# A change to a kernel

A Trainium2 kernel in Tile. Each change is traced through the code before it is run; then its result is given, and at the end why.

## The inputs

From the reference program:

~~~python
kernel_name = 'mk_xattn_ffn_d2_seqx_r8_87b434'
~~~

The reference program's inputs, by name, type and shape:

~~~text
x: float32 [32, 64, 512]
ctx_4096: float32 [32, 64, 512]
L0_xattn_Wq: float32 [512, 4096]
L0_xattn_bq: float32 [4096]
L0_xattn_Wkv: float32 [512, 2048]
L0_xattn_bkv: float32 [2048]
L0_xattn_Wo: float32 [4096, 512]
L0_xattn_bo: float32 [512]
L0_ffn_gate_w: float32 [512, 8]
L0_ffn_up_w: float32 [512, 1024]
L0_ffn_down_w: float32 [1024, 512]
L0_ffn_fc1_w: float32 [512, 256]
L0_ffn_fc2_w: float32 [256, 512]
L0_ffn_expert_w: float32 [256, 256]
L0_ffn_ln_gamma: float32 [512]
L0_ffn_ln_beta: float32 [512]
L1_xattn_wq: float32 [512, 512]
L1_xattn_wk: float32 [128, 512]
L1_xattn_wv: float32 [128, 512]
L1_xattn_wo: float32 [512, 512]
L1_xattn_ln_w: float32 [512]
L1_ffn_W_gate: float32 [512, 8]
L1_ffn_b_gate: float32 [8]
L1_ffn_W_e: float32 [8, 512, 512]
L1_ffn_b_e: float32 [8, 512]
~~~

## The kernel

This version passes the check below.

~~~python
import math
from contextlib import ExitStack
import concourse.bass as bass
import concourse.tile as tile
from concourse import mybir
from concourse.masks import make_identity
from concourse._compat import with_exitstack
F32 = mybir.dt.float32
AF = mybir.ActivationFunctionType
ALU = mybir.AluOpType
AX = mybir.AxisListType
PSUM = bass.MemoryType.PSUM
P = 128
T = 2048
HID = 512
KT = HID // P
CH = 512
NC = T // CH
TT = CH // P
NG = 8
NE = 8
EPS = 1e-5
@with_exitstack
def layers(ctx: ExitStack, tc: tile.TileContext, a: dict, out: bass.AP):
    nc = tc.nc
    const = ctx.enter_context(tc.tile_pool(name="const", bufs=1))
    xpool = ctx.enter_context(tc.tile_pool(name="xres", bufs=1))
    fpool = ctx.enter_context(tc.tile_pool(name="featT", bufs=NC))
    wpool = ctx.enter_context(tc.tile_pool(name="weights", bufs=2))
    work = ctx.enter_context(tc.tile_pool(name="work", bufs=2))
    small = ctx.enter_context(tc.tile_pool(name="small", bufs=4))
    psum = ctx.enter_context(tc.tile_pool(name="psum", bufs=2, space=PSUM))
    def t8(name):
        return work.tile([P, 4, 512], F32, tag="t8", name=name, bufs=4)
    def t4(name):
        return work.tile([P, 2, 512], F32, tag="t4", name=name, bufs=4)
    def t2(name):
        return work.tile([P, 512], F32, tag="t2", name=name, bufs=5)
    def ps_mm(name):
        return psum.tile([P, 512], F32, tag="mm", name=name, bufs=4)
    def ps_sc(name):
        return psum.tile([P, 512], F32, tag="sc", name=name, bufs=2)
    def ps_tr(name):
        return psum.tile([P, 512], F32, tag="tr", name=name, bufs=2)
    def accumulate(ps, pairs):
        for i, (lhsT, rhs) in enumerate(pairs):
            nc.tensor.matmul(ps, lhsT, rhs, start=(i == 0), stop=(i == len(pairs) - 1))
    def slot(name):
        return wpool.tile([P, 5120], F32, tag="w", name=name)
    def rows(ap):
        return ap.rearrange("(k p) n -> p k n", p=P)
    def part(w, at, k, n):
        return w[:, at : at + k * n].rearrange("p (k n) -> p k n", k=k)
    def load_attn0(g):
        w = slot(f"w_a{g}")
        wq, wk = part(w, 0, KT, 512), part(w, 2048, KT, P)
        wv, wo = part(w, 2560, KT, P), part(w, 3072, 4, HID)
        nc.sync.dma_start(wk, rows(a["Wkv"][:, g * P : (g + 1) * P]))
        nc.sync.dma_start(wq, rows(a["Wq"][:, g * 512 : (g + 1) * 512]))
        nc.sync.dma_start(wv, rows(a["Wkv"][:, (NG + g) * P : (NG + g + 1) * P]))
        nc.sync.dma_start(wo, rows(a["Wo"][g * 512 : (g + 1) * 512, :]))
        return wq, wk, wv, wo
    def load_up():
        w = slot("w_up")
        up, fc1 = part(w, 0, KT, 1024), part(w, 4096, KT, 256)
        nc.sync.dma_start(up, rows(a["up_w"]))
        nc.sync.dma_start(fc1, rows(a["fc1_w"]))
        return up, fc1
    def load_down():
        w = slot("w_down")
        down, fc2 = part(w, 0, 8, HID), part(w, 4096, 2, HID)
        nc.sync.dma_start(down, rows(a["down_w"]))
        nc.sync.dma_start(fc2, rows(a["fc2_w"]))
        return down, fc2
    def load_attn1():
        w = slot("w_b")
        wq, wk = part(w, 0, KT, HID), part(w, 2048, KT, P)
        wv, wo = part(w, 2560, KT, P), part(w, 3072, 4, HID)
        nc.sync.dma_start(wk, rows(a["wk1"]))
        nc.sync.dma_start(wq, rows(a["wq1"]))
        nc.sync.dma_start(wv, rows(a["wv1"]))
        nc.sync.dma_start(wo, rows(a["wo1"]))
        return wq, wk, wv, wo
    def load_experts(e):
        w = slot(f"w_e{e}")
        res = []
        for i in range(2):
            we = part(w, i * 2048, KT, HID)
            be = w[:, 4096 + i * 512 : 4096 + (i + 1) * 512]
            nc.sync.dma_start(we, rows(a["W_e"][e + i]))
            nc.sync.dma_start(be, a["b_e"][e + i : e + i + 1, :].broadcast_to([P, HID]))
            res.append((we, be))
        return res
    xs, ctxT = [], []
    for c in range(NC):
        for t in range(TT):
            i = c * TT + t
            x = xpool.tile([P, HID], F32, tag=f"x{i}", name=f"x{i}")
            nc.sync.dma_start(x, a["x"][i * P : (i + 1) * P, :])
            xs.append(x)
        if c == 0:
            w_next = load_attn0(0)
        ct = xpool.tile([P, KT, CH], F32, tag=f"ctx{c}", name=f"ctx{c}")
        nc.sync.dma_start(ct, rows(a["ctxT"][:, c * CH : (c + 1) * CH]))
        ctxT.append(ct)
    def constant(name, shape, src):
        t = const.tile(shape, F32, tag=name, name=name)
        nc.gpsimd.dma_start(t, src)
        return t
    ident = const.tile([P, P], F32, tag="ident", name="ident")
    make_identity(nc, ident)
    bq = constant("bq", [P, 32], a["bqT"])
    bkv = constant("bkv", [P, 16], a["bkvT"])
    bo = constant("bo", [P, HID], a["bo"].broadcast_to([P, HID]))
    gate0 = constant("gate0", [P, KT, NE], rows(a["gate_w"]))
    expert_w = constant("expert_w", [P, 2, 256], rows(a["expert_w"]))
    gamma = constant("gamma", [P, HID], a["gamma"].broadcast_to([P, HID]))
    beta = constant("beta", [P, HID], a["beta"].broadcast_to([P, HID]))
    ln_w = constant("ln_w", [P, KT], a["ln_wT"])
    gate1 = constant("gate1", [P, KT, NE], rows(a["W_gate"]))
    b_gate = constant("b_gate", [P, NE], a["b_gate"].broadcast_to([P, NE]))
    head_mask = const.tile([P, NG], F32, tag="head_mask", name="head_mask")
    nc.gpsimd.memset(head_mask, 1.0)
    nc.gpsimd.affine_select(
        out=head_mask, in_=head_mask, compare_op=ALU.is_ge, fill=0.0,
        base=0, pattern=[[-16, NG]], channel_multiplier=1,
    )
    nc.gpsimd.affine_select(
        out=head_mask, in_=head_mask, compare_op=ALU.is_ge, fill=0.0,
        base=15, pattern=[[16, NG]], channel_multiplier=-1,
    )
    half_mask = const.tile([P, 2], F32, tag="half_mask", name="half_mask")
    nc.gpsimd.memset(half_mask, 0.0)
    nc.gpsimd.memset(half_mask[0:64, 0:1], 1.0)
    nc.gpsimd.memset(half_mask[64:128, 1:2], 1.0)
    earlier = const.tile([P, NE, NE], F32, tag="earlier", name="earlier")
    nc.gpsimd.memset(earlier, 1.0)
    nc.gpsimd.affine_select(
        out=earlier, in_=earlier, compare_op=ALU.is_gt, fill=0.0,
        base=0, pattern=[[1, NE], [-1, NE]], channel_multiplier=0,
    )
    def inv_sqrt(v, name):
        s = small.tile([P, TT], F32, tag="sqrt", name=f"sq_{name}")
        nc.scalar.activation(s, v, AF.Sqrt)
        y = small.tile([P, TT], F32, tag="rsqrt", name=f"rs_{name}")
        nc.vector.reciprocal(y, s)
        u = small.tile([P, TT], F32, tag="newton", name=f"nw_{name}")
        nc.vector.tensor_tensor(u, v, y, ALU.mult)
        nc.vector.tensor_tensor(u, u, y, ALU.mult)
        nc.vector.tensor_scalar(u, u, -0.5, 1.5, ALU.mult, ALU.add)
        nc.vector.tensor_tensor(y, y, u, ALU.mult)
        return y
    def row_stats(tiles, name):
        mv = small.tile([P, TT, 2], F32, tag="mv", name=f"mv_{name}")
        for t, x in enumerate(tiles):
            st = small.tile([P, 6], F32, tag="bnst", name=f"st_{name}_{t}")
            nc.vector.bn_stats(st, x)
            nc.vector.bn_aggr(mv[:, t, :], st)
        v = small.tile([P, TT], F32, tag="var", name=f"v_{name}")
        nc.vector.tensor_scalar(v, mv[:, :, 1], EPS, None, ALU.add)
        return mv, inv_sqrt(v, name)
    def normalized_T(c, name, rms_w=None):
        tiles = xs[c * TT : (c + 1) * TT]
        mv, rstd = row_stats(tiles, name)
        if rms_w is not None:
            ms = small.tile([P, TT], F32, tag="ms", name=f"ms_{name}")
            nc.vector.tensor_tensor(ms, mv[:, :, 1], rstd, ALU.mult)
            nc.vector.tensor_tensor(ms, ms, rstd, ALU.mult)
            nc.vector.tensor_scalar(ms, ms, EPS, None, ALU.add)
            r = inv_sqrt(ms, f"{name}r")
            nc.vector.tensor_tensor(rstd, rstd, r, ALU.mult)
        res = fpool.tile([P, KT, CH], F32, tag="featT", name=f"fT_{name}")
        for t, x in enumerate(tiles):
            h = t2(f"h_{name}_{t}")
            nc.vector.tensor_scalar(
                h, x, mv[:, t, 0:1], rstd[:, t : t + 1], ALU.subtract, ALU.mult
            )
            pt = ps_tr(f"pt_{name}_{t}").rearrange("p (k n) -> p k n", k=KT)
            for k in range(KT):
                nc.tensor.transpose(pt[:, k, :], h[:, k * P : (k + 1) * P], ident)
            dst = res[:, :, t * P : (t + 1) * P]
            if rms_w is None:
                nc.scalar.copy(dst, pt)
            else:
                nc.vector.tensor_tensor(
                    dst, pt, rms_w[:, :, None].broadcast_to([P, KT, P]), ALU.mult
                )
        return res
    def softmax(dst, ps, scale, name):
        d3 = dst.rearrange("p (g m) -> p g m", g=8)
        p3 = ps.rearrange("p (g m) -> p g m", g=8)
        mx = small.tile([P, 8], F32, tag="mx", name=f"mx_{name}")
        nc.vector.tensor_reduce(mx, p3, AX.X, ALU.max)
        nc.vector.tensor_tensor(d3, p3, mx[:, :, None].broadcast_to([P, 8, 64]), ALU.subtract)
        nc.scalar.activation(dst, dst, AF.Exp, scale=scale)
        sm = small.tile([P, 8], F32, tag="sm", name=f"sm_{name}")
        nc.vector.tensor_reduce(sm, d3, AX.X, ALU.add)
        rs = small.tile([P, 8], F32, tag="rs", name=f"rs_{name}")
        nc.vector.reciprocal(rs, sm)
        nc.vector.tensor_tensor(d3, d3, rs[:, :, None].broadcast_to([P, 8, 64]), ALU.mult)
    def q_heads(qT, h):
        v = qT.rearrange("p a (b n) -> p (a b) n", n=P)
        return v[:, (h // 2) * 8 : (h // 2) * 8 + 8, (h % 2) * 64 : (h % 2) * 64 + 64]
    def q_pair(qT, p, b):
        return qT.rearrange("p a (b n) -> p (a b) n", n=P)[:, p * 8 + b, :]
    def add_to_x(i, ps):
        nc.vector.tensor_tensor(xs[i], ps, xs[i], ALU.add)
    hT = []
    for c in range(NC):
        hT.append(normalized_T(c, f"a{c}"))
        for t in range(TT):
            x = xs[c * TT + t]
            nc.gpsimd.tensor_tensor(x, x, bo, ALU.add)
    def attn0_scores(g, c, w):
        wq, wk, wv, _ = w
        n = f"a{g}_{c}"
        pk = ps_mm(f"pk_{n}")
        accumulate(pk, [(wk[:, k, :], ctxT[c][:, k, :]) for k in range(KT)])
        kT = t2(f"kT_{n}")
        nc.scalar.activation(kT, pk, AF.Identity, bias=bkv[:, g : g + 1])
        qT = t8(f"qT_{n}")
        for h in range(4):
            pq = ps_mm(f"pq_{n}_{h}")
            accumulate(
                pq, [(wq[:, k, h * P : (h + 1) * P], hT[c][:, k, :]) for k in range(KT)]
            )
            nc.scalar.activation(
                q_heads(qT, h), pq.rearrange("p (b q) -> p b q", q=64),
                AF.Identity, bias=bq[:, 4 * g + h : 4 * g + h + 1],
            )
        pv = ps_mm(f"pv_{n}")
        for t in range(TT):
            s = slice(t * P, (t + 1) * P)
            accumulate(pv[:, s], [(ctxT[c][:, k, s], wv[:, k, :]) for k in range(KT)])
        v = t2(f"v_{n}")
        nc.vector.tensor_copy(v, pv)
        at = t4(f"at_{n}")
        for p in range(2):
            sc = ps_sc(f"sc_{n}_{p}")
            for b in range(8):
                s = slice(b * 64, (b + 1) * 64)
                nc.tensor.matmul(
                    sc[:, s], q_pair(qT, p, b), kT[:, s], start=True, stop=True
                )
            softmax(at[:, p, :], sc, 1.0 / math.sqrt(128), f"{n}_{p}")
        return v, at
    def attn0_out(g, c, w, v, at):
        wo = w[3]
        n = f"o{g}_{c}"
        atT = work.tile([P, TT, 2, P], F32, tag="t4", name=f"atT_{n}", bufs=4)
        for p in range(2):
            pt = ps_tr(f"pt_{n}_{p}").rearrange("p (t n) -> p t n", t=TT)
            for t in range(TT):
                nc.tensor.transpose(pt[:, t, :], at[:, p, t * P : (t + 1) * P], ident)
            nc.scalar.copy(atT[:, :, p, :], pt)
        oT = t8(f"oT_{n}")
        o5 = oT.rearrange("p h (t r q) -> p h t r q", t=TT, r=2)
        for u in range(2):
            po = [ps_mm(f"po_{n}_{u}_{r}") for r in range(2)]
            for i in range(2):
                t = 2 * u + i
                for r in range(2):
                    rr = slice(64 * r, 64 * r + 64)
                    nc.tensor.matmul(
                        po[r][:, i * 256 : (i + 1) * 256],
                        v[rr, t * P : (t + 1) * P],
                        atT[rr, t, :, :],
                        start=True,
                        stop=True,
                    )
            for r in range(2):
                p4 = po[r].rearrange("p (t h q) -> p t h q", t=2, h=4)
                for i in range(2):
                    nc.vector.tensor_scalar(
                        o5[:, :, 2 * u + i, r, :], p4[:, i, :, :],
                        bkv[:, NG + g : NG + g + 1], None, ALU.add,
                    )
        for t in range(TT):
            pp = ps_mm(f"pp_{n}_{t}")
            accumulate(
                pp, [(oT[:, h, t * P : (t + 1) * P], wo[:, h, :]) for h in range(4)]
            )
            add_to_x(c * TT + t, pp)
    pending = None
    for g in range(NG):
        w = w_next
        if g + 1 < NG:
            w_next = load_attn0(g + 1)
        for c in range(NC):
            scored = attn0_scores(g, c, w)
            if pending is not None:
                attn0_out(*pending)
            pending = (g, c, w, *scored)
    up, fc1 = load_up()
    attn0_out(*pending)
    down, fc2 = load_down()
    for c in range(NC):
        n = f"f{c}"
        fT = normalized_T(c, n)
        lg = ps_tr(f"lg_{n}")
        for t in range(TT):
            accumulate(
                lg[:, t * NE : (t + 1) * NE],
                [(fT[:, k, t * P : (t + 1) * P], gate0[:, k, :]) for k in range(KT)],
            )
        logits = small.tile([P, TT, NE], F32, tag="lg", name=f"lgs_{n}")
        nc.vector.tensor_copy(
            logits, lg[:, : TT * NE].rearrange("p (t e) -> p t e", t=TT)
        )
        top = small.tile([P, TT, NE], F32, tag="top", name=f"top_{n}")
        for t in range(TT):
            nc.vector.max(top[:, t, :], logits[:, t, :])
        rw = small.tile([P, TT], F32, tag="rw", name=f"rw_{n}")
        nc.vector.tensor_tensor(rw, top[:, :, 0], top[:, :, 1], ALU.add)
        xl = t4(f"xl_{n}")
        for m in range(2):
            pl = ps_mm(f"pl_{n}_{m}")
            accumulate(
                pl, [(fc1[:, k, m * P : (m + 1) * P], fT[:, k, :]) for k in range(KT)]
            )
            nc.scalar.copy(xl[:, m, :], pl)
        hs = [t8(f"hs_{n}_{i}") for i in range(2)]
        for i in range(8):
            ph = ps_mm(f"ph_{n}_{i}")
            accumulate(
                ph, [(up[:, k, i * P : (i + 1) * P], fT[:, k, :]) for k in range(KT)]
            )
            r = t2(f"r_{n}_{i}")
            nc.scalar.activation(r, ph, AF.Relu)
            nc.gpsimd.tensor_tensor(hs[i // 4][:, i % 4, :], r, r, ALU.mult)
        eo = t4(f"eo_{n}")
        for m in range(2):
            pe = ps_mm(f"pe_{n}_{m}")
            accumulate(
                pe, [(expert_w[:, l, m * P : (m + 1) * P], xl[:, l, :]) for l in range(2)]
            )
            nc.scalar.copy(eo[:, m, :], pe)
        s8 = t8(f"s_{n}")
        for t in range(TT):
            s = slice(t * P, (t + 1) * P)
            pr = ps_sc(f"pr_{n}_{t}")
            accumulate(pr, [(eo[:, l, s], fc2[:, l, :]) for l in range(2)])
            rt = t2(f"rt_{n}_{t}")
            nc.scalar.activation(rt, pr, AF.Copy, scale=rw[:, t : t + 1])
            pd = ps_mm(f"pd_{n}_{t}")
            accumulate(pd, [(hs[i // 4][:, i % 4, s], down[:, i, :]) for i in range(8)])
            nc.vector.tensor_tensor(s8[:, t, :], pd, rt, ALU.add)
        mv, rstd = row_stats([s8[:, t, :] for t in range(TT)], f"{n}o")
        for t in range(TT):
            y = s8[:, t, :]
            nc.vector.tensor_scalar(
                y, y, mv[:, t, 0:1], rstd[:, t : t + 1], ALU.subtract, ALU.mult
            )
            nc.gpsimd.tensor_tensor(y, y, gamma, ALU.mult)
            nc.gpsimd.tensor_tensor(y, y, beta, ALU.add)
            x = xs[c * TT + t]
            nc.gpsimd.tensor_tensor(x, x, y, ALU.add)
        if c == NC - 1:
            wq1, wk1, wv1, wo1 = load_attn1()
            experts = {0: load_experts(0)}
    def attn1_project(c):
        n = f"b{c}"
        rT = normalized_T(c, n, ln_w)
        pk = ps_mm(f"pk_{n}")
        accumulate(pk, [(wk1[:, k, :], ctxT[c][:, k, :]) for k in range(KT)])
        kT = t2(f"kT_{n}")
        nc.scalar.copy(kT, pk)
        vb = t8(f"vb_{n}").rearrange("p b (i n) -> p (b i) n", n=P)
        for u in range(2):
            pv = ps_mm(f"pv_{n}_{u}")
            for i in range(4):
                b = 4 * u + i
                for r in range(2):
                    accumulate(
                        pv[64 * r : 64 * r + 64, i * P : (i + 1) * P],
                        [
                            (ctxT[c][:, k, b * 64 : (b + 1) * 64], wv1[:, k, :])
                            for k in range(KT)
                        ],
                    )
            nc.vector.tensor_tensor(
                vb[:, 4 * u : 4 * u + 4, :].rearrange("p b (g h d) -> p (b g) h d", h=2, d=16),
                pv.rearrange("p (b h d) -> p b h d", h=2, d=16),
                half_mask[:, None, :, None].broadcast_to([P, 16, 2, 16]),
                ALU.mult,
            )
        qT = t8(f"qT_{n}")
        for j in range(4):
            pq = ps_mm(f"pq_{n}_{j}")
            accumulate(
                pq, [(wq1[:, k, j * P : (j + 1) * P], rT[:, k, :]) for k in range(KT)]
            )
            nc.scalar.copy(q_heads(qT, j), pq.rearrange("p (b q) -> p b q", q=64))
        oT = t8(f"oT_{n}")
        return kT, vb, qT, oT
    def attn1_scores(c, b, proj):
        kT, _, qT, _ = proj
        n = f"b{c}_{b}"
        s = slice(b * 64, (b + 1) * 64)
        kb = t2(f"kb_{n}")
        nc.gpsimd.tensor_tensor(
            kb.rearrange("p (g m) -> p g m", g=NG),
            kT[:, None, s].broadcast_to([P, NG, 64]),
            head_mask[:, :, None].broadcast_to([P, NG, 64]),
            ALU.mult,
        )
        at = t4(f"at_{n}")
        for p in range(2):
            sc = ps_sc(f"sc_{n}_{p}")
            nc.tensor.matmul(sc, q_pair(qT, p, b), kb, start=True, stop=True)
            softmax(at[:, p, :], sc, 0.25, f"{n}_{p}")
        return at
    def attn1_out(c, b, proj, at):
        _, vb, _, oT = proj
        n = f"v{c}_{b}"
        atT = work.tile([P, 4, 2, P], F32, tag="t4", name=f"atT_{n}", bufs=4)
        for p in range(2):
            pt = ps_tr(f"pt_{n}_{p}").rearrange("p (t n) -> p t n", t=4)
            for i in range(4):
                nc.tensor.transpose(pt[:, i, :], at[:, p, i * P : (i + 1) * P], ident)
            nc.scalar.copy(atT[:, :, p, :], pt)
        po = ps_mm(f"po_{n}")
        for i in range(4):
            nc.tensor.matmul(
                po[32 * i : 32 * i + 32, :256],
                vb[:, b, 32 * i : 32 * i + 32],
                atT[:, i, :, :],
                start=True,
                stop=True,
                tile_position=(0, 32 * i),
            )
        nc.vector.tensor_copy(
            oT[:, :, b * 64 : (b + 1) * 64],
            po[:, :256].rearrange("p (j q) -> p j q", j=4),
        )
        if b % 2 == 1:
            t = b // 2
            pp = ps_mm(f"pp_{n}")
            accumulate(
                pp, [(oT[:, j, t * P : (t + 1) * P], wo1[:, j, :]) for j in range(4)]
            )
            add_to_x(c * TT + t, pp)
    pending = None
    for c in range(NC):
        proj = attn1_project(c)
        for b in range(8):
            at = attn1_scores(c, b, proj)
            if pending is not None:
                attn1_out(*pending)
            pending = (c, b, proj, at)
    attn1_out(*pending)
    gT, keep = [], []
    for c in range(NC):
        n = f"e{c}"
        fT = normalized_T(c, n)
        gT.append(fT)
        lg = ps_tr(f"lg_{n}")
        for t in range(TT):
            accumulate(
                lg[:, t * NE : (t + 1) * NE],
                [(fT[:, k, t * P : (t + 1) * P], gate1[:, k, :]) for k in range(KT)],
            )
        logits = small.tile([P, TT, NE], F32, tag="lg", name=f"lgs_{n}")
        nc.vector.tensor_tensor(
            logits,
            lg[:, : TT * NE].rearrange("p (t e) -> p t e", t=TT),
            b_gate[:, None, :].broadcast_to([P, TT, NE]),
            ALU.add,
        )
        rank = small.tile([P, TT, NE], F32, tag="rank", name=f"rank_{n}")
        half = small.tile([P, TT, NE], F32, tag="keep", name=f"keep_{n}")
        for t in range(TT):
            other = logits[:, t, None, :].broadcast_to([P, NE, NE])
            own = logits[:, t, :, None].broadcast_to([P, NE, NE])
            same = small.tile([P, NE, NE], F32, tag="same", name=f"same_{n}_{t}", bufs=2)
            nc.vector.tensor_tensor(same, other, own, ALU.is_equal)
            nc.vector.tensor_tensor(same, same, earlier, ALU.mult)
            over = small.tile([P, NE, NE], F32, tag="over", name=f"over_{n}_{t}", bufs=2)
            nc.vector.tensor_tensor(over, other, own, ALU.is_gt)
            nc.vector.tensor_tensor(over, over, same, ALU.add)
            nc.vector.tensor_reduce(rank[:, t, :], over, AX.X, ALU.add)
        nc.vector.tensor_scalar(half, rank, 1.5, 0.5, ALU.is_lt, ALU.mult)
        keep.append(half)
    for e in range(NE):
        if e % 2 == 0 and e + 2 < NE:
            experts[e + 2] = load_experts(e + 2)
        we, be = experts[e - e % 2][e % 2]
        for i in range(NC * TT):
            c, t = divmod(i, TT)
            n = f"y{e}_{i}"
            py = ps_mm(f"p{n}")
            accumulate(
                py, [(gT[c][:, k, t * P : (t + 1) * P], we[:, k, :]) for k in range(KT)]
            )
            y = t2(n)
            nc.vector.tensor_tensor(y, py, be, ALU.add)
            nc.scalar.activation(y, y, AF.Relu, scale=keep[c][:, t, e : e + 1])
            nc.gpsimd.tensor_tensor(xs[i], xs[i], y, ALU.add)
            if e == NE - 1:
                nc.sync.dma_start(out[i * P : (i + 1) * P, :], xs[i])
def kernel(
    x, ctx_4096, L0_xattn_Wq, L0_xattn_bq, L0_xattn_Wkv, L0_xattn_bkv, L0_xattn_Wo,
    L0_xattn_bo, L0_ffn_gate_w, L0_ffn_up_w, L0_ffn_down_w, L0_ffn_fc1_w, L0_ffn_fc2_w,
    L0_ffn_expert_w, L0_ffn_ln_gamma, L0_ffn_ln_beta, L1_xattn_wq, L1_xattn_wk, L1_xattn_wv,
    L1_xattn_wo, L1_xattn_ln_w, L1_ffn_W_gate, L1_ffn_b_gate, L1_ffn_W_e, L1_ffn_b_e,
):
    import numpy as np
    import concourse.bacc as bacc
    from concourse.bass_utils import run_bass_kernel_spmd
    laid = {
        "x": x.reshape(T, HID),
        "ctxT": ctx_4096.reshape(T, HID).T,
        "Wq": L0_xattn_Wq,
        "bqT": L0_xattn_bq.reshape(32, P).T,
        "Wkv": L0_xattn_Wkv,
        "bkvT": L0_xattn_bkv.reshape(16, P).T,
        "Wo": L0_xattn_Wo,
        "bo": L0_xattn_bo.reshape(1, HID),
        "gate_w": L0_ffn_gate_w,
        "up_w": L0_ffn_up_w,
        "down_w": L0_ffn_down_w,
        "fc1_w": L0_ffn_fc1_w,
        "fc2_w": L0_ffn_fc2_w,
        "expert_w": L0_ffn_expert_w,
        "gamma": L0_ffn_ln_gamma.reshape(1, HID),
        "beta": L0_ffn_ln_beta.reshape(1, HID),
        "wq1": L1_xattn_wq.reshape(NG, 4, 16, HID).transpose(3, 1, 0, 2).reshape(HID, HID),
        "wk1": L1_xattn_wk.T,
        "wv1": L1_xattn_wv.T,
        "wo1": L1_xattn_wo.reshape(HID, NG, 4, 16).transpose(2, 1, 3, 0).reshape(HID, HID),
        "ln_wT": L1_xattn_ln_w.reshape(KT, P).T,
        "W_gate": L1_ffn_W_gate,
        "b_gate": L1_ffn_b_gate.reshape(1, NE),
        "W_e": L1_ffn_W_e,
        "b_e": L1_ffn_b_e,
    }
    nc = bacc.Bacc("TRN2", target_bir_lowering=False, num_devices=1)
    arrays, aps = {}, {}
    for name, v in laid.items():
        v = np.ascontiguousarray(v)
        arrays[f"in_{name}"] = v
        aps[name] = nc.dram_tensor(
            f"in_{name}", v.shape, mybir.dt.from_np(v.dtype), kind="ExternalInput"
        ).ap()
    out = nc.dram_tensor("out_0", (T, HID), F32, kind="ExternalOutput").ap()
    with tile.TileContext(nc) as tc:
        layers(tc, aps, out)
    r = run_bass_kernel_spmd(nc, [arrays], core_ids=[0])
    return r.results[0]["out_0"].reshape(x.shape)
~~~

## The check

Each version is built for the chip and then run in the instruction-level simulator with its race detector on. The run must end, and the outputs must be finite and agree with the reference within bounds. A version can fail by a data race, a semaphore race, a deadlock, NaN or inf, wrong values, a read of memory that it has not written, or a refusal by the build. The simulator fills memory that was never written with NaN and refuses most reads of bytes that still belong to an earlier tile. Tile gives a tile its slot at its first write; tiles of one tag take their slots in the order in which the code first writes them, while other ready work may be reordered; a deadlock over slots is found when the kernel is built.

## Change 1, to the kernel above

~~~diff
--- before.py
+++ after.py
@@ -6,6 +6,7 @@
 from concourse.masks import make_identity
 from concourse._compat import with_exitstack
 F32 = mybir.dt.float32
+I32 = mybir.dt.int32
 AF = mybir.ActivationFunctionType
 ALU = mybir.AluOpType
 AX = mybir.AxisListType
@@ -25,11 +26,12 @@
     nc = tc.nc
     const = ctx.enter_context(tc.tile_pool(name="const", bufs=1))
     xpool = ctx.enter_context(tc.tile_pool(name="xres", bufs=1))
-    fpool = ctx.enter_context(tc.tile_pool(name="featT", bufs=NC))
     wpool = ctx.enter_context(tc.tile_pool(name="weights", bufs=2))
     work = ctx.enter_context(tc.tile_pool(name="work", bufs=2))
     small = ctx.enter_context(tc.tile_pool(name="small", bufs=4))
     psum = ctx.enter_context(tc.tile_pool(name="psum", bufs=2, space=PSUM))
+    dram = ctx.enter_context(tc.tile_pool(name="dram", bufs=1, space=bass.MemoryType.DRAM))
+    arena = xpool.tile([P, NE, KT, HID], F32, tag="arena", name="arena")
     def t8(name):
         return work.tile([P, 4, 512], F32, tag="t8", name=name, bufs=4)
     def t4(name):
@@ -73,24 +75,20 @@
         nc.sync.dma_start(fc2, rows(a["fc2_w"]))
         return down, fc2
     def load_attn1():
-        w = slot("w_b")
-        wq, wk = part(w, 0, KT, HID), part(w, 2048, KT, P)
-        wv, wo = part(w, 2560, KT, P), part(w, 3072, 4, HID)
+        w, u = slot("w_b"), slot("w_bk")
+        wq, wo = part(w, 0, KT, HID), part(w, 2048, 4, HID)
+        vb = u[:, 0:4096].rearrange("p (b n) -> p b n", n=P)
+        kT = [w[:, 4096:4608], w[:, 4608:5120], u[:, 4096:4608], u[:, 4608:5120]]
+        wkv = t4("w_kv")
+        wk, wv = (wkv[:, i, :].rearrange("p (k n) -> p k n", k=KT) for i in range(2))
         nc.sync.dma_start(wk, rows(a["wk1"]))
+        nc.sync.dma_start(wv, rows(a["wv1"]))
         nc.sync.dma_start(wq, rows(a["wq1"]))
-        nc.sync.dma_start(wv, rows(a["wv1"]))
         nc.sync.dma_start(wo, rows(a["wo1"]))
-        return wq, wk, wv, wo
-    def load_experts(e):
-        w = slot(f"w_e{e}")
-        res = []
-        for i in range(2):
-            we = part(w, i * 2048, KT, HID)
-            be = w[:, 4096 + i * 512 : 4096 + (i + 1) * 512]
-            nc.sync.dma_start(we, rows(a["W_e"][e + i]))
-            nc.sync.dma_start(be, a["b_e"][e + i : e + i + 1, :].broadcast_to([P, HID]))
-            res.append((we, be))
-        return res
+        return wq, wk, wv, wo, kT, vb
+    def load_experts():
+        for e in range(NE):
+            nc.sync.dma_start(arena[:, e], rows(a["W_e"][e]))
     xs, ctxT = [], []
     for c in range(NC):
         for t in range(TT):
@@ -100,7 +98,7 @@
             xs.append(x)
         if c == 0:
             w_next = load_attn0(0)
-        ct = xpool.tile([P, KT, CH], F32, tag=f"ctx{c}", name=f"ctx{c}")
+        ct = arena[:, NC + c]
         nc.sync.dma_start(ct, rows(a["ctxT"][:, c * CH : (c + 1) * CH]))
         ctxT.append(ct)
     def constant(name, shape, src):
@@ -113,9 +111,6 @@
     bkv = constant("bkv", [P, 16], a["bkvT"])
     bo = constant("bo", [P, HID], a["bo"].broadcast_to([P, HID]))
     gate0 = constant("gate0", [P, KT, NE], rows(a["gate_w"]))
-    expert_w = constant("expert_w", [P, 2, 256], rows(a["expert_w"]))
-    gamma = constant("gamma", [P, HID], a["gamma"].broadcast_to([P, HID]))
-    beta = constant("beta", [P, HID], a["beta"].broadcast_to([P, HID]))
     ln_w = constant("ln_w", [P, KT], a["ln_wT"])
     gate1 = constant("gate1", [P, KT, NE], rows(a["W_gate"]))
     b_gate = constant("b_gate", [P, NE], a["b_gate"].broadcast_to([P, NE]))
@@ -139,6 +134,19 @@
         out=earlier, in_=earlier, compare_op=ALU.is_gt, fill=0.0,
         base=0, pattern=[[1, NE], [-1, NE]], channel_multiplier=0,
     )
+    before = const.tile([P, P], F32, tag="before", name="before")
+    nc.gpsimd.memset(before, 1.0)
+    nc.gpsimd.affine_select(
+        out=before, in_=before, compare_op=ALU.is_gt, fill=0.0,
+        base=0, pattern=[[1, P]], channel_multiplier=-1,
+    )
+    ones = const.tile([P, P], F32, tag="ones", name="ones")
+    nc.gpsimd.memset(ones, 1.0)
+    steps = const.tile([P, 32], F32, tag="steps", name="steps")
+    nc.gpsimd.iota(
+        steps, pattern=[[1, 32]], base=0, channel_multiplier=0,
+        allow_small_or_imprecise_dtypes=True,
+    )
     def inv_sqrt(v, name):
         s = small.tile([P, TT], F32, tag="sqrt", name=f"sq_{name}")
         nc.scalar.activation(s, v, AF.Sqrt)
@@ -159,7 +167,7 @@
         v = small.tile([P, TT], F32, tag="var", name=f"v_{name}")
         nc.vector.tensor_scalar(v, mv[:, :, 1], EPS, None, ALU.add)
         return mv, inv_sqrt(v, name)
-    def normalized_T(c, name, rms_w=None):
+    def normalized_T(c, name, rms_w=None, res=None, rows_=None):
         tiles = xs[c * TT : (c + 1) * TT]
         mv, rstd = row_stats(tiles, name)
         if rms_w is not None:
@@ -169,9 +177,10 @@
             nc.vector.tensor_scalar(ms, ms, EPS, None, ALU.add)
             r = inv_sqrt(ms, f"{name}r")
             nc.vector.tensor_tensor(rstd, rstd, r, ALU.mult)
-        res = fpool.tile([P, KT, CH], F32, tag="featT", name=f"fT_{name}")
+        if res is None:
+            res = t8(f"fT_{name}")
         for t, x in enumerate(tiles):
-            h = t2(f"h_{name}_{t}")
+            h = t2(f"h_{name}_{t}") if rows_ is None else rows_[:, t, :]
             nc.vector.tensor_scalar(
                 h, x, mv[:, t, 0:1], rstd[:, t : t + 1], ALU.subtract, ALU.mult
             )
@@ -207,7 +216,7 @@
         nc.vector.tensor_tensor(xs[i], ps, xs[i], ALU.add)
     hT = []
     for c in range(NC):
-        hT.append(normalized_T(c, f"a{c}"))
+        hT.append(normalized_T(c, f"a{c}", res=arena[:, c]))
         for t in range(TT):
             x = xs[c * TT + t]
             nc.gpsimd.tensor_tensor(x, x, bo, ALU.add)
@@ -291,6 +300,11 @@
             if pending is not None:
                 attn0_out(*pending)
             pending = (g, c, w, *scored)
+    expert_w = arena[:, 0, 0, :].rearrange("p (k n) -> p k n", k=2)
+    gamma, beta = arena[:, 0, 1, :], arena[:, 0, 2, :]
+    nc.sync.dma_start(expert_w, rows(a["expert_w"]))
+    nc.sync.dma_start(gamma, a["gamma"].broadcast_to([P, HID]))
+    nc.sync.dma_start(beta, a["beta"].broadcast_to([P, HID]))
     up, fc1 = load_up()
     attn0_out(*pending)
     down, fc2 = load_down()
@@ -356,16 +370,12 @@
             x = xs[c * TT + t]
             nc.gpsimd.tensor_tensor(x, x, y, ALU.add)
         if c == NC - 1:
-            wq1, wk1, wv1, wo1 = load_attn1()
-            experts = {0: load_experts(0)}
-    def attn1_project(c):
-        n = f"b{c}"
-        rT = normalized_T(c, n, ln_w)
+            wq1, wk1, wv1, wo1, kT1, vb1 = load_attn1()
+    def attn1_keys(c):
+        n = f"k{c}"
         pk = ps_mm(f"pk_{n}")
         accumulate(pk, [(wk1[:, k, :], ctxT[c][:, k, :]) for k in range(KT)])
-        kT = t2(f"kT_{n}")
-        nc.scalar.copy(kT, pk)
-        vb = t8(f"vb_{n}").rearrange("p b (i n) -> p (b i) n", n=P)
+        nc.scalar.copy(kT1[c], pk)
         for u in range(2):
             pv = ps_mm(f"pv_{n}_{u}")
             for i in range(4):
@@ -378,12 +388,16 @@
                             for k in range(KT)
                         ],
                     )
+            b = 8 * c + 4 * u
             nc.vector.tensor_tensor(
-                vb[:, 4 * u : 4 * u + 4, :].rearrange("p b (g h d) -> p (b g) h d", h=2, d=16),
+                vb1[:, b : b + 4, :].rearrange("p b (g h d) -> p (b g) h d", h=2, d=16),
                 pv.rearrange("p (b h d) -> p b h d", h=2, d=16),
                 half_mask[:, None, :, None].broadcast_to([P, 16, 2, 16]),
                 ALU.mult,
             )
+    def attn1_queries(c):
+        n = f"b{c}"
+        rT = normalized_T(c, n, ln_w)
         qT = t8(f"qT_{n}")
         for j in range(4):
             pq = ps_mm(f"pq_{n}_{j}")
@@ -391,16 +405,14 @@
                 pq, [(wq1[:, k, j * P : (j + 1) * P], rT[:, k, :]) for k in range(KT)]
             )
             nc.scalar.copy(q_heads(qT, j), pq.rearrange("p (b q) -> p b q", q=64))
-        oT = t8(f"oT_{n}")
-        return kT, vb, qT, oT
-    def attn1_scores(c, b, proj):
-        kT, _, qT, _ = proj
+        return qT
+    def attn1_scores(c, b, qT):
         n = f"b{c}_{b}"
         s = slice(b * 64, (b + 1) * 64)
         kb = t2(f"kb_{n}")
         nc.gpsimd.tensor_tensor(
             kb.rearrange("p (g m) -> p g m", g=NG),
-            kT[:, None, s].broadcast_to([P, NG, 64]),
+            kT1[c][:, None, s].broadcast_to([P, NG, 64]),
             head_mask[:, :, None].broadcast_to([P, NG, 64]),
             ALU.mult,
         )
@@ -410,8 +422,8 @@
             nc.tensor.matmul(sc, q_pair(qT, p, b), kb, start=True, stop=True)
             softmax(at[:, p, :], sc, 0.25, f"{n}_{p}")
         return at
-    def attn1_out(c, b, proj, at):
-        _, vb, _, oT = proj
+    pair = {}
+    def attn1_out(c, b, at):
         n = f"v{c}_{b}"
         atT = work.tile([P, 4, 2, P], F32, tag="t4", name=f"atT_{n}", bufs=4)
         for p in range(2):
@@ -423,81 +435,193 @@
         for i in range(4):
             nc.tensor.matmul(
                 po[32 * i : 32 * i + 32, :256],
-                vb[:, b, 32 * i : 32 * i + 32],
+                vb1[:, 8 * c + b, 32 * i : 32 * i + 32],
                 atT[:, i, :, :],
                 start=True,
                 stop=True,
                 tile_position=(0, 32 * i),
             )
+        if b % 2 == 0:
+            pair["o"] = t2(f"oT_{n}").rearrange("p (j q) -> p j q", j=4)
+        oT = pair["o"]
         nc.vector.tensor_copy(
-            oT[:, :, b * 64 : (b + 1) * 64],
+            oT[:, :, (b % 2) * 64 : (b % 2) * 64 + 64],
             po[:, :256].rearrange("p (j q) -> p j q", j=4),
         )
         if b % 2 == 1:
-            t = b // 2
             pp = ps_mm(f"pp_{n}")
-            accumulate(
-                pp, [(oT[:, j, t * P : (t + 1) * P], wo1[:, j, :]) for j in range(4)]
-            )
-            add_to_x(c * TT + t, pp)
+            accumulate(pp, [(oT[:, j, :], wo1[:, j, :]) for j in range(4)])
+            add_to_x(c * TT + b // 2, pp)
+    GT = T // 2
+    NL = GT // P
+    NT = 2 * GT // P + NE - 1
+    xg = [dram.tile([NT * P, HID], F32, name=f"xg{i}") for i in range(2)]
+    yg = [dram.tile([NT * P, HID], F32, name=f"yg{i}") for i in range(2)]
+    def route(i):
+        n = f"e{i}"
+        hs, keep = [], small.tile([P, NL, NE], F32, tag="keep", name=f"keep_{n}", bufs=2)
+        for u in range(2):
+            c = 2 * i + u
+            h = t8(f"h_{n}_{u}")
+            hs.append(h)
+            fT = normalized_T(c, f"{n}{u}", rows_=h)
+            lg = ps_tr(f"lg_{n}_{u}")
+            for t in range(TT):
+                accumulate(
+                    lg[:, t * NE : (t + 1) * NE],
+                    [(fT[:, k, t * P : (t + 1) * P], gate1[:, k, :]) for k in range(KT)],
+                )
+            logits = small.tile([P, TT, NE], F32, tag="lg", name=f"lgs_{n}_{u}")
+            nc.vector.tensor_tensor(
+                logits,
+                lg[:, : TT * NE].rearrange("p (t e) -> p t e", t=TT),
+                b_gate[:, None, :].broadcast_to([P, TT, NE]),
+                ALU.add,
+            )
+            rank = small.tile([P, TT, NE], F32, tag="rank", name=f"rank_{n}_{u}")
+            for t in range(TT):
+                other = logits[:, t, None, :].broadcast_to([P, NE, NE])
+                own = logits[:, t, :, None].broadcast_to([P, NE, NE])
+                same = small.tile([P, NE, NE], F32, tag="same", name=f"same_{n}_{u}{t}", bufs=2)
+                nc.vector.tensor_tensor(same, other, own, ALU.is_equal)
+                nc.vector.tensor_tensor(same, same, earlier, ALU.mult)
+                over = small.tile([P, NE, NE], F32, tag="over", name=f"over_{n}_{u}{t}", bufs=2)
+                nc.vector.tensor_tensor(over, other, own, ALU.is_gt)
+                nc.vector.tensor_tensor(over, over, same, ALU.add)
+                nc.vector.tensor_reduce(rank[:, t, :], over, AX.X, ALU.add)
+            nc.vector.tensor_scalar(keep[:, u * TT : (u + 1) * TT, :], rank, 1.5, None, ALU.is_lt)
+        cnt = ps_tr(f"cnt_{n}")
+        k2 = keep.rearrange("p t e -> p (t e)")
+        nc.tensor.matmul(cnt[:, 0:64], before, k2, start=True, stop=True)
+        nc.tensor.matmul(cnt[:, 64:128], ones, k2, start=True, stop=True)
+        tot = small.tile([P, NL, NE], F32, tag="tot", name=f"tot_{n}", bufs=2)
+        nc.vector.tensor_copy(tot, cnt[:, 64:128].rearrange("p (t e) -> p t e", t=NL))
+        run = small.tile([P, NL + 1, NE], F32, tag="run", name=f"run_{n}", bufs=2)
+        nc.vector.memset(run[:, 0, :], 0.0)
+        for t in range(NL):
+            nc.vector.tensor_tensor(run[:, t + 1, :], run[:, t, :], tot[:, t, :], ALU.add)
+        lst = small.tile([P, 3, NE], F32, tag="lst", name=f"lst_{n}", bufs=2)
+        cmp = small.tile([P, NE, NE], F32, tag="same", name=f"cmp_{n}", bufs=2)
+        nc.vector.tensor_scalar(lst[:, 2, :], run[:, NL, :], 1.0 / P, None, ALU.mult)
+        nc.vector.tensor_tensor(
+            cmp,
+            lst[:, 2, :, None].broadcast_to([P, NE, NL]),
+            steps[:, None, 0:NL].broadcast_to([P, NE, NL]),
+            ALU.is_gt,
+        )
+        nc.vector.tensor_reduce(lst[:, 0, :], cmp, AX.X, ALU.add)
+        nc.vector.tensor_tensor(
+            cmp, lst[:, 0, None, :].broadcast_to([P, NE, NE]), earlier, ALU.mult
+        )
+        nc.vector.tensor_reduce(lst[:, 1, :], cmp, AX.X, ALU.add)
+        nc.vector.tensor_tensor(lst[:, 2, :], lst[:, 0, :], lst[:, 1, :], ALU.add)
+        own = small.tile([1, NT, NE], F32, tag="own", name=f"own_{n}", bufs=2)
+        nc.vector.tensor_tensor(
+            own,
+            lst[0:1, 2, None, :].broadcast_to([1, NT, NE]),
+            steps[0:1, 0:NT, None].broadcast_to([1, NT, NE]),
+            ALU.is_le,
+        )
+        ex = small.tile([1, NT], F32, tag="ex", name=f"ex_{n}", bufs=2)
+        nc.vector.tensor_reduce(ex, own, AX.X, ALU.add)
+        exi = small.tile([1, NT], I32, tag="exi", name=f"exi_{n}", bufs=2)
+        nc.vector.tensor_scalar(exi, ex, float(NE - 1), None, ALU.min)
+        pos = small.tile([P, NL, NE], F32, tag="pos", name=f"pos_{n}", bufs=2)
+        nc.vector.tensor_tensor(
+            pos, cnt[:, 0:64].rearrange("p (t e) -> p t e", t=NL), run[:, 0:NL, :], ALU.add
+        )
+        off = small.tile([P, NE], F32, tag="off", name=f"off_{n}", bufs=2)
+        nc.vector.tensor_scalar(off, lst[:, 1, :], float(P), None, ALU.mult)
+        nc.vector.tensor_tensor(
+            pos, pos, off[:, None, :].broadcast_to([P, NL, NE]), ALU.add
+        )
+        nc.vector.tensor_tensor(pos, pos, keep, ALU.mult)
+        two = small.tile([P, 2, NL], F32, tag="two", name=f"two_{n}", bufs=2)
+        nc.vector.tensor_reduce(two[:, 1, :], pos, AX.X, ALU.max)
+        nc.vector.tensor_reduce(two[:, 0, :], pos, AX.X, ALU.add)
+        nc.vector.tensor_tensor(two[:, 0, :], two[:, 0, :], two[:, 1, :], ALU.subtract)
+        at = small.tile([P, 2, NL], I32, tag="at_", name=f"row_{n}", bufs=2)
+        nc.vector.tensor_copy(at, two)
+        for t in range(NL):
+            for r in range(2):
+                nc.gpsimd.indirect_dma_start(
+                    out=xg[i],
+                    out_offset=bass.IndirectOffsetOnAxis(ap=at[:, r, t : t + 1], axis=0),
+                    in_=hs[t // TT][:, t % TT, :],
+                    in_offset=None,
+                )
+        return at, exi
+    def load_rows(i, j0):
+        m = min(4, NT - j0)
+        xr = t8(f"xr_{i}_{j0}")
+        nc.sync.dma_start(
+            xr[:, 0:m, :], xg[i][j0 * P : (j0 + m) * P, :].rearrange("(m p) n -> p m n", p=P)
+        )
+        return xr
+    def expert_tile(i, j, xr, exi):
+        n = f"{i}_{j}"
+        v = [
+            nc.values_load(
+                exi[0:1, j : j + 1], engines=[e], min_val=0, max_val=NE - 1,
+                skip_runtime_bounds_check_because="a count of lists, cut at NE - 1",
+            )
+            for e in (mybir.EngineType.PE, mybir.EngineType.DVE)
+        ]
+        pt = ps_tr(f"px_{n}").rearrange("p (k n) -> p k n", k=KT)
+        for k in range(KT):
+            nc.tensor.transpose(pt[:, k, :], xr[:, j % 4, k * P : (k + 1) * P], ident)
+        xT = work.tile([P, KT, P], F32, tag="t4", name=f"xT_{n}", bufs=4)
+        nc.scalar.copy(xT, pt)
+        py = ps_mm(f"py_{n}")
+        flat = arena.rearrange("p e k n -> p (e k) n")
+        accumulate(
+            py, [(xT[:, k, :], flat[:, bass.ds(v[0] * KT + k, 1), :]) for k in range(KT)]
+        )
+        y = t2(f"y_{n}")
+        nc.vector.tensor_tensor(y, py, be1[:, bass.ds(v[1], 1), :], ALU.add)
+        nc.scalar.activation(y, y, AF.Relu, scale=0.5)
+        nc.sync.dma_start(yg[i][j * P : (j + 1) * P, :], y)
+    def combine(i, t, at):
+        n = f"{i}_{t}"
+        x = xs[i * NL + t]
+        ys = t4(f"ys_{n}")
+        for r in range(2):
+            nc.gpsimd.indirect_dma_start(
+                out=ys[:, r, :],
+                out_offset=None,
+                in_=yg[i],
+                in_offset=bass.IndirectOffsetOnAxis(ap=at[:, r, t : t + 1], axis=0),
+            )
+        nc.vector.tensor_tensor(ys[:, 0, :], ys[:, 0, :], ys[:, 1, :], ALU.add)
+        nc.vector.tensor_tensor(x, x, ys[:, 0, :], ALU.add)
+        nc.sync.dma_start(out[(i * NL + t) * P : (i * NL + t + 1) * P, :], x)
+    for c in range(NC):
+        attn1_keys(c)
+    load_experts()
     pending = None
+    routed = []
     for c in range(NC):
-        proj = attn1_project(c)
+        qT = attn1_queries(c)
         for b in range(8):
-            at = attn1_scores(c, b, proj)
+            at = attn1_scores(c, b, qT)
             if pending is not None:
                 attn1_out(*pending)
-            pending = (c, b, proj, at)
+            pending = (c, b, at)
+            if c == 2 and b == 0:
+                routed.append(route(0))
     attn1_out(*pending)
-    gT, keep = [], []
-    for c in range(NC):
-        n = f"e{c}"
-        fT = normalized_T(c, n)
-        gT.append(fT)
-        lg = ps_tr(f"lg_{n}")
-        for t in range(TT):
-            accumulate(
-                lg[:, t * NE : (t + 1) * NE],
-                [(fT[:, k, t * P : (t + 1) * P], gate1[:, k, :]) for k in range(KT)],
-            )
-        logits = small.tile([P, TT, NE], F32, tag="lg", name=f"lgs_{n}")
-        nc.vector.tensor_tensor(
-            logits,
-            lg[:, : TT * NE].rearrange("p (t e) -> p t e", t=TT),
-            b_gate[:, None, :].broadcast_to([P, TT, NE]),
-            ALU.add,
-        )
-        rank = small.tile([P, TT, NE], F32, tag="rank", name=f"rank_{n}")
-        half = small.tile([P, TT, NE], F32, tag="keep", name=f"keep_{n}")
-        for t in range(TT):
-            other = logits[:, t, None, :].broadcast_to([P, NE, NE])
-            own = logits[:, t, :, None].broadcast_to([P, NE, NE])
-            same = small.tile([P, NE, NE], F32, tag="same", name=f"same_{n}_{t}", bufs=2)
-            nc.vector.tensor_tensor(same, other, own, ALU.is_equal)
-            nc.vector.tensor_tensor(same, same, earlier, ALU.mult)
-            over = small.tile([P, NE, NE], F32, tag="over", name=f"over_{n}_{t}", bufs=2)
-            nc.vector.tensor_tensor(over, other, own, ALU.is_gt)
-            nc.vector.tensor_tensor(over, over, same, ALU.add)
-            nc.vector.tensor_reduce(rank[:, t, :], over, AX.X, ALU.add)
-        nc.vector.tensor_scalar(half, rank, 1.5, 0.5, ALU.is_lt, ALU.mult)
-        keep.append(half)
+    be1 = slot("be")[:, 0 : NE * HID].rearrange("p (e n) -> p e n", e=NE)
     for e in range(NE):
-        if e % 2 == 0 and e + 2 < NE:
-            experts[e + 2] = load_experts(e + 2)
-        we, be = experts[e - e % 2][e % 2]
-        for i in range(NC * TT):
-            c, t = divmod(i, TT)
-            n = f"y{e}_{i}"
-            py = ps_mm(f"p{n}")
-            accumulate(
-                py, [(gT[c][:, k, t * P : (t + 1) * P], we[:, k, :]) for k in range(KT)]
-            )
-            y = t2(n)
-            nc.vector.tensor_tensor(y, py, be, ALU.add)
-            nc.scalar.activation(y, y, AF.Relu, scale=keep[c][:, t, e : e + 1])
-            nc.gpsimd.tensor_tensor(xs[i], xs[i], y, ALU.add)
-            if e == NE - 1:
-                nc.sync.dma_start(out[i * P : (i + 1) * P, :], xs[i])
+        nc.sync.dma_start(be1[:, e, :], a["b_e"][e : e + 1, :].broadcast_to([P, HID]))
+    routed.append(route(1))
+    for i in range(2):
+        at, exi = routed[i]
+        for j in range(NT):
+            if j % 4 == 0:
+                xr = load_rows(i, j)
+            expert_tile(i, j, xr, exi)
+        for t in range(NL):
+            combine(i, t, at)
 def kernel(
     x, ctx_4096, L0_xattn_Wq, L0_xattn_bq, L0_xattn_Wkv, L0_xattn_bkv, L0_xattn_Wo,
     L0_xattn_bo, L0_ffn_gate_w, L0_ffn_up_w, L0_ffn_down_w, L0_ffn_fc1_w, L0_ffn_fc2_w,
~~~

### Trace

1. Hunks in order.
- `I32` is added. The `featT` pool is removed, and a DRAM pool plus `arena` [P, 8, 4, 512] are added.
- `load_attn1` takes two `w` slots and one `t4`. `load_experts` writes all of `arena`.
- `ctxT` moves to `arena[:, 4..7]` and `hT` to `arena[:, 0..3]`. `expert_w`, `gamma` and `beta` move to `arena[:, 0]`.
- The constants `before`, `ones` and `steps` are added.
- `normalized_T` gains `res` and `rows_`. Its default result is now a `t8`.
- Layer 1 splits into `attn1_keys` and `attn1_queries`, with `pair["o"]` as a `t2`.
- New functions: `route`, `load_rows`, `expert_tile`, `combine`. New DRAM tiles: `xg`, `yg`, with NT = 2048/128 + 7 = 23, or 2944 rows each.
- The tail runs two halves of routed experts.

2. Does SBUF hold it? Large parts: arena 65536, x 32768, weights 40960, t8 32768, t4 16384, t2 10240, in total 198656 bytes. Constants, padded to 32 bytes: 512+128+64+2048+128+32+128+32+32+32+256+512+512+128 = 4544. Small tags: 640 (sqrt, rsqrt, newton, var, ms), 256 (mv, bnst), 384 (mx, sm, rs), 512 lg, 512 top, 128 rw, 512 rank, 1024 same and over, 512 keep, 512 tot, 576 run, 192 lst, 1472 own, 384 ex and exi, 512 pos, 64 off, 256 two and at_. That is 8448. The sum is 211648 against about 208 KiB, so about 1,200 bytes remain. PSUM tags still total eight banks.

3. Are arena bytes overwritten early? `hT` slices are last read in `attn0_scores(7, 3)`, traced before the DMAs into `expert_w`, `gamma` and `beta`. `load_experts()` is traced after four `attn1_keys`, the last readers of `ctxT`, and after the FFN's use of `gamma`. All are slices of one tile, so the accesses are ordered by overlap. Expert e fills `arena[:, e]`, and `flat` index `v*KT + k` reaches at most 7*4+3 = 31, within 32.

4. Can weight slots deadlock? `w_b` and `w_bk` follow `w_up` and `w_down`, whose last readers are in the FFN at c = 3, traced before. `be` comes after the final `attn1_out`, when `w_b` and `w_bk` have had their last reads. Three w tiles in this order need only two slots. `w_kv` occupies one of four `t4` slots until `attn1_keys(3)`.

5. Do `t8` slots suffice in `route(0)`? Live at c = 2, b = 0: `qT`. Then h0, fT0, h1 make four. fT1 can take fT0's slot once the gate matmuls have read it, and those depend on nothing later. At `route(0)` the call `attn1_out(1, 7)` has already been made, so x tiles 0..7 are complete. `pair["o"]` has its last read at odd b, and five `t2` slots cover it beside `kb`.

6. Is the key/value layout right? For c = 3, u = 1: b = 28, slice 28:32 of 32 blocks. `attn1_out` reads `8*c + b`, at most 31. `kT1[2]` and `kT1[3]` sit at u[4096:5120], clear of `vb`.

7. Routing arithmetic. `before[p', p]` is one where p > p', so `cnt[:, 0:64]` counts earlier rows of a tile. `ones` gives totals. The two start matmuls share a bank but use disjoint columns and neither accumulates further, so the cleared bits do no harm. `run[t+1] = run[t] + tot[t]`. `lst[0]` = ceil(total/128), with 1024 rows giving exactly 8. `earlier[a, b]` is one for b < a, so `lst[1]` is the first tile. `own` counts lists ended by j, cut at 7. The sum of ceilings is at most floor((2048 + 8*127)/128) = 23, which fits NT and 32 steps.

8. Row positions: only two entries per token survive `keep`. The maximum and the sum minus the maximum recover both, even when one position is 0. Positions within a scatter are unique, as the indirect DMA needs. `Relu` with scale 0.5 matches the former 0.5 in `keep`.

9. Operands: the arena moving operand is [P, 1, 512] against a [P, 512] output. The existing matmuls already mix [rr, 2, 128] with flat 256 columns. For `tensor_tensor(y, py, be1[:, bass.ds(v[1], 1), :], ALU.add)` the ranks differ while the element counts agree; the printed code does not decide whether the builder minds. GpSimd gets no PSUM operand. Int32 goes to SBUF only.

10. Who writes `xg` before `load_rows`? Only the scatters: 8 tiles * 2 * 128 = 2048 rows. `load_rows` reads j0 = 0, 4, ..., 20, in all 23 * 128 = 2944 rows. At least 896 rows are therefore read unwritten on every input. They are the tails of each expert's list and any tiles past the last list. No memset or DMA fills `xg` first.

11. Does that stay harmless? The first trip, i = 0, j = 0, takes `xr[:, 0, :]`. If expert 0 has 250 rows, tile 1 has six unwritten rows holding NaN. `nc.tensor.transpose(pt[:, k, :], xr[:, j % 4, ...], ident)` reads them. If the transpose is evaluated as the product `in.T @ identity`, NaN times zero spreads a NaN row over all 128 columns and so into real tokens. If it passes values through, NaN stays in the padding columns of `xT`. In that case it still goes through `py`, the bias add and `yg`, while the gather skips those rows. Either way non-finite values occur on the way. In the last group, j = 20..22, whole tiles are likely unwritten.

12. Remaining: every `yg` row is written before it can be gathered. `combine` uses distinct x and output rows. `exi` and `at` have two buffers for two halves. The DMA orders on `xg` and `yg` rest on completion waits generated for tile dependencies, and no handwritten semaphore exists.

13. Weighing: space, slots and routing arithmetic hold. The certain fault is the read of at least 896 unwritten `xg` rows per half, carrying NaN into the PE, ScalarE and VectorE. It could be reported as an unwritten read, but the fill value makes NaN on the way the likelier first symptom. A pass remains possible only if the padding NaN is tolerated and stays in its own rows. The forecast is NaN.

Verdict before the run: it produces NaN or inf (chance of passing: 30 in 100).

### Result

The version produced NaN or inf.

~~~text
NonfiniteError: xg0_6205 has 7168 nan elements, 2.734375%
~~~

## Trying a fix

Step 10 found it. The 7168 elements of `xg0` are 14 rows of 512; 2.734375% makes the read 262144 elements, one four-tile `load_rows`. Both `xg` tiles need finite contents in every row before the scatters; `yg` is written whole.

~~~diff
--- before.py
+++ after.py
@@ -596,4 +596,13 @@
         nc.vector.tensor_tensor(x, x, ys[:, 0, :], ALU.add)
         nc.sync.dma_start(out[(i * NL + t) * P : (i * NL + t + 1) * P, :], x)
+    zero = t8("zero")
+    nc.vector.memset(zero, 0.0)
+    for i in range(2):
+        for j0 in range(0, NT, 4):
+            m = min(4, NT - j0)
+            nc.sync.dma_start(
+                xg[i][j0 * P : (j0 + m) * P, :].rearrange("(m p) n -> p m n", p=P),
+                zero[:, 0:m, :],
+            )
     for c in range(NC):
         attn1_keys(c)
~~~

Twelve DMAs write all 2944 rows of each `xg`, and the scatters, whose output is the whole tile, are ordered after them. The zero tile borrows one of four `t8` slots before layer 1, so SBUF does not grow, and its readers depend on no later tile. Padding then stays finite and is never gathered. The main risk is a hidden fault in the expert loop or gather, which the stopped run had not reached. Chance of passing: 80 in 100.

The patched version passed the check.

The run confirms that zeros in both `xg` tiles close the fault and that the code behind it, expert loop and gather included, passes; the patched version was not run on a chip. It cures the fault: padding rows now hold defined values. It gives up little: a `t8` slot for a while, and writes to 2048 rows per half that the scatters overwrite. Zeroing `xr` would not serve, since the load overwrites it.

## Why change 1 failed

The deciding rule comes from the check's description: memory never written holds NaN, and a version fails by NaN or by a read of memory that it has not written. A load of whole tiles therefore needs a writer for the padding rows too, even though `combine` never gathers their results. Before the change no such rows existed: `normalized_T` filled each tile of `gT`, every expert ran over all tokens, and `keep` zeroed the unchosen ones.

Chip: unclear, not run. Without the simulator's NaN fill, the unwritten DRAM rows would presumably hold arbitrary old bytes. Finite ones stay in rows that `combine` skips. The Trainium skill's TensorE page gives transpose as `out = in.T @ identity`; whether a NaN bit pattern would spread to real tokens there stays open.

The trace in hindsight. The forecast was right, and step 10 decided it. The sum of step 2 (211648 bytes, about 1,200 spare) and the bound of 23 tiles in step 7 recount correctly. Step 11 left open how the transpose treats NaN; the message names `xg0`, which only `load_rows` reads, so the run stopped at that load, before the transpose mattered. Step 9's doubt about the differing ranks is settled for build and simulator by the patched version, which keeps those lines; so are the slot questions of steps 4 and 5. Nothing there is settled for a chip.

To carry over. When a change packs rows into lists padded to whole tiles in a DRAM buffer, compare the number of rows scattered with the number loaded, and look for a write that covers the padding before the first full-tile read.
